# A change to a kernel

A Trainium2 kernel in raw Bass. Each change is traced through the code before it is run; then its result is given, and at the end why.

## The inputs

The reference program's inputs, by name, type and shape:

~~~text
x: float32 [3125, 128]
src: int32 [103125]
dst: int32 [103125]
edge_attr_64: float32 [103125, 64]
L0_gnn_W1: float32 [128, 128]
L0_gnn_b1: float32 [128]
L0_gnn_W2: float32 [128, 128]
L0_gnn_b2: float32 [128]
L1_gnn_W_in: float32 [128, 128]
L1_gnn_b_in: float32 [128]
L1_gnn_W_out: float32 [128, 128]
L1_gnn_b_out: float32 [128]
L1_gnn_w_ih: float32 [384, 256]
L1_gnn_w_hh: float32 [384, 128]
L1_gnn_b_ih: float32 [384]
L1_gnn_b_hh: float32 [384]
L2_gnn_u: float32 [64, 64]
L2_gnn_w1: float32 [256, 256]
L2_gnn_b1: float32 [256]
L2_gnn_w2: float32 [256, 256]
L2_gnn_b2: float32 [256]
L2_gnn_w3: float32 [256, 128]
L2_gnn_b3: float32 [128]
L3_gnn_Ws0: float32 [128, 256]
L3_gnn_Wn0: float32 [128, 256]
L3_gnn_b0: float32 [256]
L3_gnn_Ws1: float32 [256, 128]
L3_gnn_Wn1: float32 [256, 128]
L3_gnn_b1: float32 [128]
~~~

## The kernel

This version passes the check below. Parts that the changes do not touch are left out, as marked.

~~~python
from contextlib import ExitStack
import concourse.bass as bass
from concourse import mybir
F32 = mybir.dt.float32
F32R = mybir.dt.float32r
BF16 = mybir.dt.bfloat16
FP16 = mybir.dt.float16
U8 = mybir.dt.uint8
I32 = mybir.dt.int32
ALU = mybir.AluOpType
ACT = mybir.ActivationFunctionType
AX = mybir.AxisListType
N = 3125
E = 103125
D = 128
DE = 64
LO, HI = 125, 25
BW = 5
NBK = N // BW
# ... lines 20 to 29 left out
NE = N // EW
# ... lines 31 to 33 left out
EPP = E // LO
GE = 33
NG = E // GE
GP = EPP // GE
# ... lines 38 to 43 left out
CH = 392
NC = 8
NP = CH * NC
# ... lines 47 to 55 left out
assert LO * HI == N and EPP * LO == E and GP * GE == EPP and NBK * BW == N and NQ * QL == NBK and NE * EW == N and NGP * 2 - 1 == NE
def gnn_program(nc, x, src, dst, edge_attr, p, out):
    with ExitStack() as ctx:
        def sb(name, shape, dt):
            return ctx.enter_context(nc.sbuf_tensor(name, shape, dt))
        def sem(name):
            return ctx.enter_context(nc.semaphore(name))
# ... lines 63 to 65 left out
        rowb = sb("rowb", [D, NP], F32)
# ... lines 67 to 71 left out
        ident = sb("ident", [128, 128], F32)
# ... lines 73 to 77 left out
        tmp = sb("tmp", [D, 4, CH], F32)
        n_small = sb("n_small", [LO, 144], F32)
        dis_col = sb("dis_col", [LO, HI], F32)
        in_inv = sb("in_inv", [LO, HI], F32)
        out_inv = sb("out_inv", [LO, HI], F32)
        small = sb("small", [D, 16], F32)
        ones_bf = small[:, 11:12].bitcast(BF16)[:, 0:1]
        row_junk = tmp[:LO, :, :].rearrange("p a b -> p (a b)").bitcast(U8)[:, 0:NP]
        f_cur = sb("f_cur", [LO, 2, 2, D], F32R)
        dis_tmp = tmp[:LO, 3, 0:HI]
# ... lines 88 to 93 stand in the diff
        before = free[:, 0:GP * NS * 2].bitcast(BF16).rearrange("p (g b) -> p g b", g=GP)
        at_free = GP * NS * 2 + 700
        block_no = free[:, at_free:at_free + NS * 2].bitcast(FP16)
        last_dst = free[:, at_free + 2000:at_free + 2000 + GP * 4].bitcast(F32)
        unsorted = free[:, at_free + 4000:at_free + 4000 + EPP * 4].bitcast(F32)
        dst_i = free[:, at_free + 8000:at_free + 8000 + EPP * 4].bitcast(I32)
        dst_next = free[:, at_free + 12000:at_free + 12000 + EPP * 4].bitcast(I32)
        lists_i = f_hi[:, :, :].rearrange("p a b -> p (a b)").bitcast(I32)[:, 0:NQ * 2 * SLOTS]
# ... lines 102 to 111 left out
        rowb_bf = rowb[:, :].bitcast(BF16)
        tmp_f = tmp[:, :, :].rearrange("p a b -> p (a b)")
# ... lines 114 to 134 left out
        wt = {n: wl1[:, (i + 3) * D:(i + 4) * D] for i, n in enumerate(w_order)}
# ... lines 136 to 160 left out
        g_rows = tmp[:LO, 0, 0:2 * D]
        g_rows_r = f_cur[:, 0, :, :].rearrange("p a f -> p (a f)")
# ... lines 163 to 168 left out
        g_flag = small[0:1, 15:16].bitcast(I32)
        s = {n: sem(n) for n in (
            "edges_in x_in w_in const_made far_made tail_out table_out last_made starts_made idx_made pool_w dve_w act_w "
            "slots_clean list_made list_t list_kept lo_hot key_hot dst_hot unit_made unit_kept ea_made ea_kept deg_t "
            "deg_read raw_in raw_t raw_kept xt_made xt_kept f_hi_made f_lo_made nodes_made set_d_ready set_d_used "
            "set_a_ready set_a_used sum_kept fm_done fm_kept fm_more pre_made gate_h norm_t norm_var norm_sd norm_scale "
            "norm_za norm_zd norm_back xt_a xt_d g_redo row_made row_kept dis_ready in_ready out_ready row_counted "
            "pads_made y_made tile_conv tile_t tile_ev_a tile_ev_d f_cur_made rows_used tsum_kept gates_done gate_r gate_z "
# ... lines 177 to 188 stand in the diff
        def wait_stored(eng, k):
            eng.wait_ge(out_done[k % 3], 16 * (k // 3 + 1))
        class Count:
            def __init__(self):
                self.n = 0
            def next(self):
                self.n += 1
                return self.n
        def units_until(g):
            return sum(1 for u in UNITS if u[0] <= g)
# ... lines 199 to 202 left out
        def chunk(c):
            return slice(c * CH, (c + 1) * CH) if isinstance(c, int) else bass.ds(c * CH, CH)
# ... lines 205 to 218 left out
        GROUPS = [(g, min(4, HI - g)) for g in range(0, HI, 4)]
        NGR = len(GROUPS)
        NORM_BANK = ((2, 3, 4, 5, 6, 7, 2), (4, 5, 6, 4, 5, 6, 5), (5, 6, 7, 5, 6, 7, 2), (4, 5, 6, 7, 4, 5, 6))
        BACK_BANK = ((4, 5, 6, 7, 4, 5, 6), (7, 7, 7, 7, 7, 7, 7), (4, 5, 6, 7, 4, 5, 6))
        PARTS_OF = ((0, 3, 5, NGR), (0, 3, 5, NGR), (0, 3, 5, NGR), (0, 3, 5, NGR))
        ACT_SCALES = ((0, 1, 2, 3, 4, 5), (0, 1, 2), (3, 4), (0, 1, 2, 3, 4, 6))
        chunks_for = [-(-(g + n) * LO // CH) for g, n in GROUPS]
        def part_of(i, k):
            return max(p for p, first in enumerate(PARTS_OF[i][:-1]) if first <= k)
        def parts_until(i, part):
            return sum(len(b) - 1 for b in PARTS_OF[:i]) + part + 1
        def part_tiles(i, part):
            a, b = PARTS_OF[i][part], PARTS_OF[i][part + 1]
            return GROUPS[a][0], sum(GROUPS[b - 1])
        def n_place(i, part):
            g0, g1 = part_tiles(i, part)
            m = g1 - g0
            if i in (1, 2):
                two = 12 * (part % 2)
                return dict(stats=n_small[:, 0:6 * m].rearrange("p (h s) -> p h s", s=6), gap=in_inv[:, 0:m], sum=dis_col[:, 0:m],
                            var=n_small[:, 72:72 + m], sd=n_small[:, 84:84 + m],
                            scale=n_small[:, 96 + two:96 + two + m], shift=n_small[:, 120 + two:120 + two + m])
            whole = tmp[:LO, 3, :]
            places = {name: whole[:, (6 + j) * HI + g0:(6 + j) * HI + g1] for j, name in enumerate(("gap", "sum", "var", "sd", "scale", "shift"))}
            return dict(places, stats=whole[:, 6 * g0:6 * g1].rearrange("p (h s) -> p h s", s=6))
        def n_whole(name):
            j = ("gap", "sum", "var", "sd", "scale", "shift").index(name)
            return tmp[:LO, 3, (6 + j) * HI:(7 + j) * HI]
        def z_group(i, k):
            g, n = GROUPS[k]
# ... lines 249 to 256 left out
        def scaled_count(i, k):
            act_side = scaled_by_act(i, k)
            return sum(1 for a in range(i + 1) for b in range(NGR if a < i else k + 1) if scaled_by_act(a, b) == act_side)
# ... lines 260 to 263 left out
        def wait_back(eng, i, k):
            act_side = back_by_act(i, k)
            n = sum(1 for a in range(i + 1) for b in range(NGR if a < i else k + 1) if back_by_act(a, b) == act_side)
            eng.wait_ge(s["xt_a" if act_side else "xt_d"], n)
        def wait_back_all(eng, i, k=NGR - 1):
            for b in {k, max(k - 1, 0)}:
                wait_back(eng, i, b)
        def norm_columns(i, k, h):
            g, n = GROUPS[k]
            if i == 3 and n == 4:
                return wa[:, g * LO + h:(g + n) * LO:4]
            return wa[:, (g + h) * LO:(g + h + 1) * LO]
# ... lines 276 to 281 stand in the diff
        def rows_of_out(k):
            g, n = GROUPS[k]
            return out[g * LO:(g + n) * LO, :].rearrange("(p q) f -> p (q f)", q=n)
        def l2_hidden(st, c, m):
            return tmp[:, 2 * (c % 2) + m, :] if st else wb[:, chunk(2 * (c % 2) + m)]
# ... lines 287 to 292 stand in the diff
        def general_sources(pool, k, taken, after):
            source, target = GENERAL[k]
            with pool.If(taken):
                for name, value in after:
                    pool.wait_ge(s[name], value)
                nc.gpsimd.iota(node_no, pattern=[[1, NP]], base=0, channel_multiplier=0,
                               allow_small_or_imprecise_dtypes=True).then_inc(s["g_table_made"], 1)
                if isinstance(source, str):
                    nc.gpsimd.memset(g_rows[:, 0:D], 1.0).then_inc(s["g_table_made"], 1)
                else:
                    for part, f in enumerate((f_hi, f_lo)):
# ... lines 304 to 308 left out
                with pool.Fori(0, EPP) as j:
                    pool.wait_ge(s["g_used"], j + (EPP * k + 1))
                    pool.dma_start(g_key_i, target.rearrange("(p e) -> p e", p=LO)[:, bass.ds(j, 1)]).then_inc(g_loaded[k], 16)
                    if source == "attr":
                        pool.dma_start(g_rows[:, 0:DE],
                                       edge_attr.rearrange("(p e) f -> p (e f)", p=LO)[:, bass.ds(j * DE, DE)]).then_inc(g_rows_in[k], 16)
                    elif source != "ones":
                        pool.dma_start(g_idx, source.rearrange("(p e) -> p e", p=LO)[:, bass.ds(j, 1)]).then_inc(g_loaded[k], 16)
                        pool.wait_ge(g_loaded[k], j * 32 + 32)
                        pool.nop().then_inc(s["g_idx_seen"], 1)
                        nc.gpsimd.indirect_dma_start(g_rows, None, feat_d,
                                                     bass.IndirectOffsetOnAxis(g_idx, 0)).then_inc(g_rows_in[k], 16)
                pool.wait_ge(s["g_kept"], k + 1)
        def general_one_hots(dve, k, taken, keep):
            step = 16 if isinstance(GENERAL[k][0], str) else 32
            with dve.If(taken):
                dve.wait_ge(s["g_table_made"], 2 * k + 2)
                with dve.Fori(0, EPP) as j:
                    dve.wait_ge(g_loaded[k], j * step + step)
                    dve.wait_ge(s["g_used"], j + (EPP * k + 1))
                    nc.vector.tensor_copy(g_key, g_key_i).then_inc(s["g_key_made"], 1)
                    dve.wait_ge(s["g_key_made"], j + (EPP * k + 1))
# ... lines 331 to 337 stand in the diff
                last.then_inc(s["g_kept"], 1)
                dve.wait_ge(s["g_kept"], k + 1)
        def general_products(pe, k, taken, after):
            source = GENERAL[k][0]
            kind, rows = (F32, g_rows) if isinstance(source, str) else (F32R, g_rows_r)
            rows_of = {"attr": [slice(0, DE + 1)], "ones": [slice(0, D)]}.get(source if isinstance(source, str) else "", [slice(0, D), slice(D, 2 * D)])
            def column(j, first=False, final=False):
                pe.wait_ge(s["g_hot"], j + (EPP * k + 1))
# ... lines 346 to 352 stand in the diff
                                                start=first and i == 0, stop=final and i == len(rows_of) - 1)
                last.then_inc(s["g_used"], 1)
            with pe.If(taken):
                pe.wait_ge(s["g_table_made"], 2 * k + 2)
                for name, value in after:
                    pe.wait_ge(s[name], value)
                column(0, first=True)
                with pe.Fori(1, EPP - 1) as j:
                    column(j)
                column(EPP - 1, final=True)
# ... lines 363 to 367 left out
        def _(sp):
            sp.dma_start(dst_i[0:112, :], dst[0:112 * EPP].rearrange("(p e) -> p e", e=EPP)).then_inc(s["edges_in"], 16)
            sp.dma_start(dst_i[112:LO, :], dst[112 * EPP:E].rearrange("(p e) -> p e", e=EPP)).then_inc(s["edges_in"], 16)
            for k, ids in enumerate((dst, src)):
                for g0, g1 in ((0, BULK), (BULK, DIRECT)):
                    sp.dma_start(lists_d[g0:g1, k * SLOTS:(k + 1) * SLOTS],
                                 bass.AP(ids.tensor, GE * g0, ap=[[GE, g1 - g0], [1, SLOTS]])).then_inc(s["table_out"], 16)
            sp.wait_ge(s["starts_made"], 1)
            sp.wait_ge(s["slots_clean"], 1)
            for e in range(NE):
# ... lines 378 to 380 left out
                sp.dma_start(ea_in[e % RE][:, :, 0:DE], edge_attr[bass.ds(first, ECAP), :].rearrange("(p j) c -> p j c", j=TE)).then_inc(ea_ready[e % RE], 16)
                if e % 2 == 0:
                    sp.dma_start(dst_e[:, e % RE, :], dst[bass.ds(first, ECAP)].rearrange("(p j) -> p j", j=TE)).then_inc(dst_ready[e % RE], 16)
# ... lines 384 to 393 left out
                if e == X_FROM:
                    sp.wait_ge(s["fold_kept"], 2)
                if e >= X_FROM and (e - X_FROM) % 3 == 0 and (e - X_FROM) // 3 < HI:
                    h = (e - X_FROM) // 3
                    sp.dma_start(wa[:LO, h * D:(h + 1) * D], x[h * LO:(h + 1) * LO, :]).then_inc(s["x_in"], 16)
            taken = flag_of(sp)
            with sp.If(taken):
                sp.wait_ge(s["g_kept"], 1)
# ... lines 402 to 407 stand in the diff
            sp.dma_start(l2w1u, p["L2_gnn_w1"][D + DE:256, :]).then_inc(s["l2w_in"], 16)
            sp.dma_start(l2w3, p["L2_gnn_w3"].rearrange("(k p) n -> p k n", k=2)).then_inc(s["l2w_in"], 16)
            sp.wait_ge(s["gates_done"], 4 * NC - 2)
            sp.dma_start(l2w2, p["L2_gnn_w2"].rearrange("(k p) n -> p k n", k=2)).then_inc(s["l2w_in"], 16)
            sp.wait_ge(s["l2_y"], NC)
            sp.dma_start(ws0, p["L3_gnn_Ws0"]).then_inc(s["l3w_in"], 16)
            sp.dma_start(wn0, p["L3_gnn_Wn0"]).then_inc(s["l3w_in"], 16)
            sp.dma_start(ws1, p["L3_gnn_Ws1"].rearrange("(k p) n -> p k n", k=2)).then_inc(s["l3w_in"], 16)
            sp.dma_start(wn1, p["L3_gnn_Wn1"].rearrange("(k p) n -> p k n", k=2)).then_inc(s["l3w_in"], 16)
            for k, (g, n) in enumerate(GROUPS):
# ... lines 418 to 421 left out
            with sp.If(taken):
                sp.wait_ge(s["g_redo"], R_NODES + 8)
                for k, (g, n) in enumerate(GROUPS):
                    sp.dma_start(rows_of_out(k), wb[:LO, g * D:(g + n) * D]).then_inc(s["deg_again"], 16)
                sp.wait_ge(s["deg_again"], 39 + 16 * NGR)
        @block.gpsimd
        def _(pool):
# ... lines 429 to 431 left out
            nc.gpsimd.memset(ident[:, :], 0.0).then_inc(s["pool_w"], 1)
            nc.gpsimd.memset(ident_bf[:, :], 0.0).then_inc(s["pool_w"], 1)
            pool.wait_ge(s["pool_w"], 2)
            for m in (ident, ident_bf):
# ... lines 436 to 440 left out
            nc.gpsimd.memset(eaT[:, N:NP], 0.0).then_inc(s["pad_made"], 1)
# ... lines 442 to 453 left out
            for q in range(NQ):
                pool.wait_ge(s["idx_made"], q + 1)
                nc.gpsimd.indirect_dma_start(lists_i[:, q * 2 * SLOTS:(q + 1) * 2 * SLOTS], None, lists_d,
                                             bass.IndirectOffsetOnAxis(list_idx[:QL, q:q + 1], 0)).then_inc(list_in[q], 16)
            pool.wait_ge(s["flag_part"], 1)
            nc.gpsimd.memset(counts[:, :, N:NP], 0).then_inc(s["pad_made"], 1)
# ... lines 460 to 462 left out
            for k, c in enumerate((C_BIN, C_BOUT)):
# ... lines 464 to 468 left out
            for q in range(2):
                general_sources(pool, 1 + q, taken, [("sum_kept", NC * (q + 1)), ("row_counted", NC * (q + 1) + 1 - q), ("f_hi_made", NGR * (q + 1)), ("f_lo_made", NGR * (q + 1))])
            general_sources(pool, 3, taken, [("sum_kept", NC * 3), ("row_counted", HI)])
            pool.wait_ge(s["f_lo_made"], 3 * NGR)
            pool.wait_ge(s["f_hi_made"], 3 * NGR)
            def current(n, h, j):
                pool.wait_ge(s["rows_used"], n)
                for part, f in enumerate((f_hi, f_lo)):
                    tile = f[:, bass.ds(j, 1), :] if not isinstance(j, int) else f[:, j:j + 1, :]
# ... lines 478 to 487 left out
            for q in (3, 4):
                general_sources(pool, 3 + q, taken, [("sum_kept", NC * (q + 1)), ("f_hi_made", NGR * (q + 1)), ("f_lo_made", NGR * (q + 1))])
        @block.scalar
        def _(act):
            def col_load(c, ap, n):
                act.dma_start(cols[0:ap.shape[0] // n, c:c + n], ap.rearrange("(k p) -> p k", k=n)).then_inc(s["w_in"], 16)
            for k, ids in enumerate((dst, src)):
# ... lines 495 to 498 left out
            act.dma_start(dst_next[0:112, :], dst[1:112 * EPP + 1].rearrange("(p e) -> p e", e=EPP)).then_inc(s["next_in"], 16)
            act.dma_start(dst_next[112:LO - 1, :], dst[112 * EPP + 1:E - EPP + 1].rearrange("(p e) -> p e", e=EPP)).then_inc(s["next_in"], 16)
            act.dma_start(dst_next[LO - 1:LO, 0:EPP - 1], dst[E - EPP + 1:E].rearrange("(p e) -> p e", p=1)).then_inc(s["next_in"], 16)
            act.dma_start(dst_next[LO - 1:LO, EPP - 1:EPP], dst[E - 1:E].rearrange("(p e) -> p e", p=1)).then_inc(s["next_in"], 16)
            act.wait_ge(s["tail_out"], 64)
            for k in range(2):
                act.dma_start(lists_d[DIRECT:TROWS, k * SLOTS:(k + 1) * SLOTS],
                              bass.AP(tail_d.tensor, k * TAILP, ap=[[GE, TROWS - DIRECT], [1, SLOTS]])).then_inc(s["table_out"], 16)
# ... lines 507 to 521 left out
            nc.scalar.activation(small[:, 10:11], mean_w[:, :], ACT.Copy).then_inc(s["act_w"], 1)
            def keep_lists(q):
                for k, kept in enumerate((lo_list, key_list)):
                    act.wait_ge(s["list_t"], 2 * q + 2)
                    nc.scalar.activation(kept[:, q * QL:(q + 1) * QL, :],
                                         bank[7][:, :].bitcast(BF16)[:, k * 256:(k + 1) * 256].rearrange("p (j c) -> p c j", j=2)[:, 0:QL, :],
                                         ACT.Copy).then_inc(s["list_kept"], 1)
            def odd_list(e):
                first = act.value_load(starts_i[0:1, e:e + 1])
                act.dma_start(dst_e[:, e % RE, :], dst[bass.ds(first, ECAP)].rearrange("(p j) -> p j", j=TE)).then_inc(dst_ready[e % RE], 16)
            def keep_weights(step):
                if step < 3:
                    n = 4 if step < 2 else 1
                    act.wait_ge(s["raw_t"], step + 1)
                    nc.scalar.activation(wl1[:, (3 + 4 * step) * D:(3 + 4 * step + n) * D], bank[7][:, 0:n * D], ACT.Copy).then_inc(s["raw_kept"], 1)
                elif step == 3:
                    act.wait_ge(s["fold_made"], 1)
                    nc.scalar.activation(bias_f, bank[7][bias_rows, 0:3 * D], ACT.Copy).then_inc(s["bias_kept"], 1)
                else:
                    g, n = ((0, 4), (4, 2))[step - 4]
                    act.wait_ge(s["fold_made"], step - 2)
                    nc.scalar.activation(wl1[:, (3 + g) * D:(3 + g + n) * D], bank[7][:, 0:n * D], ACT.Copy).then_inc(s["fold_kept"], 1)
# ... lines 544 to 548 left out
            for g in range(NGP):
                for u, (ug, i, n) in enumerate(UNITS):
# ... lines 551 to 554 left out
                    nc.scalar.activation(counts[:, :, d0:d0 + n * BW],
                                         bank[u % UB][:LO, 0:n * BK].rearrange("p (d h) -> p h d", h=HI), ACT.Copy).then_inc(s["unit_kept"], 1)
# ... lines 557 to 560 left out
                nc.scalar.activation(eaT[0:DE + 1, 2 * g * EW:(2 * g + ne) * EW], bank[5 + g % 2][0:DE + 1, 0:ne * EW], ACT.Copy).then_inc(s["ea_kept"], 1)
# ... lines 562 to 568 left out
            nc.scalar.activation(dis_tmp[:, :], in_inv[:, :], ACT.Sqrt).then_inc(s["sqrt_made"], 1)
            taken = flag_of(act)
            with act.If(taken):
                act.wait_ge(s["in_ready"], 2)
                nc.scalar.activation(dis_tmp[:, :], in_inv[:, :], ACT.Sqrt).then_inc(s["sqrt_made"], 1)
            def first_high(k):
                g, n = GROUPS[k]
                act.wait_ge(s["nodes_made"], k + 1)
                nc.scalar.activation(f_hi[:, g:g + n, :], xs[:, g:g + n, :], ACT.Copy).then_inc(s["f_hi_made"], 1)
            def keep_x(i):
# ... lines 579 to 588 stand in the diff
                                     accum_out=out_inv[:, row]).then_inc(s["row_counted"], 1)
            def widen_set(q, pair, h, u, counting=True):
                c = pair * 2 + h
                m = h * 2 + u // 2
                act.wait_ge(s["set_a_used"], pair * 4 + (16 * q + m + 1))
                nc.scalar.activation(set_buffer(u, m), counts[:, SETS[u][0]:sum(SETS[u]), chunk(c)], ACT.Copy).then_inc(s["set_a_ready"], 1)
                if q < 3 and u == 3 and counting:
                    count_leaving(c + NC * q)
# ... lines 597 to 602 left out
            def upper_halves(i):
                for k, (g, n) in enumerate(GROUPS):
                    act.wait_ge(s["nodes_made"], (1, 2)[i == 4] * NGR + k + 1)
                    nc.scalar.activation(f_hi[:, g:g + n, :], bank[4 + k % 4][:LO, 0:n * D].rearrange("p (h f) -> p h f", h=n),
                                         ACT.Copy).then_inc(s["f_hi_made"], 1)
# ... lines 608 to 611 left out
            def scaled(i, k):
                g, n = GROUPS[k]
# ... lines 614 to 622 left out
            def keep_back(i, k):
                g, n = GROUPS[k]
                act.wait_ge(s["norm_back"], NGR * i + k + 1)
                nc.scalar.activation(xT[:, g * LO:(g + n) * LO], bank[BACK_BANK[i][k]][:, 0:n * LO], ACT.Copy).then_inc(s["xt_a"], 1)
            def high_part(i, k):
                g, n = GROUPS[k]
                wait_scaled(act, i, k)
                nc.scalar.activation(f_hi[:, g:g + n, :], z_group(i, k), ACT.Copy).then_inc(s["f_hi_made"], 1)
            act.wait_ge(s["pad_made"], 2)
            for k in range(3):
                first_high(k)
            widen_set(0, 0, 0, 1)
            for k in (3, 4):
                first_high(k)
# ... lines 637 to 646 stand in the diff
                if n:
                    act.wait_ge(s["row_counted"], n)
                count_leaving(r)
            for c in range(2, NC):
                widen_set(0, c // 2, c % 2, 1)
                widen_set(0, c // 2, c % 2, 3)
            act.wait_ge(s["w_in"], 14 * 16)
            for c in range(NC):
# ... lines 655 to 690 left out
            def keep_rows(half, j, par):
                for g in range(3):
                    n = t_group(half, g)[1]
                    act.wait_ge(s["tile_t"], t_done_count(half, j, g))
                    nc.scalar.activation(stage[:, t_row(par, g):t_row(par, g) + n * LO].rearrange("p (h l) -> p h l", h=n),
                                         t_bank(g, n), ACT.Copy).then_inc(s["tile_ev_a"], 1)
            for half in range(2):
                keep_rows(half, 0, 0)
                with act.Fori(0, HI // 2) as t:
                    keep_rows(half, t * 2 + 1, 1)
# ... lines 701 to 707 stand in the diff
                act.wait_ge(s["gates_done"], 4 * c + 1)
                if c >= 1:
                    act.wait_ge(s["gate_y"], c)
                nc.scalar.activation(tmp[:, 0, :], bank[0][:, 0:CH], ACT.Sigmoid, bias=cols[:, C_BR:C_BR + 1]).then_inc(s["gate_r"], 1)
                act.wait_ge(s["gates_done"], 4 * c + 2)
                nc.scalar.activation(tmp[:, 1, :], bank[1][:, 0:CH], ACT.Sigmoid, bias=cols[:, C_BZ:C_BZ + 1]).then_inc(s["gate_z"], 1)
                if c == 6:
                    scaled(1, 0)
# ... lines 716 to 720 left out
                nc.scalar.activation(tmp[:, 3, :], tmp[:, 2, :], ACT.Tanh, bias=cols[:, C_BIH + 2:C_BIH + 3]).then_inc(s["gate_n"], 1)
# ... lines 722 to 790 left out
        def _(dve):
# ... lines 792 to 812 left out
            dve.wait_ge(s["next_in"], 64)
# ... lines 814 to 869 left out
            nc.vector.memset(rowb[:, N:NP], 0.0).then_inc(s["pads_made"], 1)
            nc.vector.memset(xT[:, N:NP], 0.0).then_inc(s["pads_made"], 1)
            def conv(q, pair, off, u):
                m = off * 3 + u // 2
                dve.wait_ge(s["set_d_used"], pair * 6 + (24 * q + m + 1))
                nc.vector.tensor_copy(set_buffer(u, m), counts[:, SETS[u][0]:sum(SETS[u]), chunk(pair * 2 + off)]).then_inc(s["set_d_ready"], 1)
# ... lines 876 to 885 left out
            nc.vector.tensor_scalar(dis_col[:, :], deg, 1.0, None, ALU.min).then_inc(s["deg_read"], 1)
# ... lines 887 to 890 left out
            with dve.If(taken):
                dve.wait_ge(s["deg_again"], 32)
                dve.wait_ge(s["sqrt_made"], 1)
                nc.vector.tensor_scalar(in_inv[:, :], dis_col[:, :], 1.0, None, ALU.max).then_inc(s["deg_again"], 1)
                dve.wait_ge(s["deg_again"], 33)
                nc.vector.reciprocal(in_inv[:, :], in_inv[:, :]).then_inc(s["in_ready"], 1)
                nc.vector.tensor_scalar(dis_col[:, :], dis_col[:, :], 1.0, None, ALU.min).then_inc(s["deg_again"], 1)
                nc.vector.tensor_copy(set_buffer(0, 0), counts[:, SETS[0][0]:sum(SETS[0]), chunk(0)]).then_inc(s["deg_again"], 1)
                dve.wait_ge(s["deg_again"], 35)
                dve.wait_ge(s["sqrt_made"], 2)
            dve.wait_ge(s["deg_read"], 1)
            dve.wait_ge(s["sqrt_made"], 1)
            nc.vector.tensor_tensor(dis_col[:, :], dis_col[:, :], dis_tmp[:, :], ALU.mult).then_inc(s["dis_ready"], 1)
            dve.wait_ge(s["dis_ready"], 1)
            dve.wait_ge(s["x_in"], 16 * HI)
            def by_degree(k):
                g, n = GROUPS[k]
                nc.vector.tensor_tensor(xs[:, g:g + n, :], xn[:, g:g + n, :],
                                        dis_col[:, g:g + n].rearrange("p (h a) -> p h a", a=1).to_broadcast([LO, n, D]),
                                        ALU.mult).then_inc(s["nodes_made"], 1)
            def first_low(k):
                g, n = GROUPS[k]
# ... lines 913 to 930 left out
            def neighbour_sum(q, dest, more=None, then=None, unrolled=False, first_last=True, squared=False, early=None):
                def keep(pair, off):
                    c = pair * 2 + off
                    if squared:
                        nc.vector.tensor_tensor(rowb[:, chunk(c)], rowb[:, chunk(c)], rowb[:, chunk(c)], ALU.mult).then_inc(s["rowb_sq"], 1)
# ... lines 936 to 938 left out
                    nc.vector.tensor_tensor(kept, bank[off][:, 0:CH], rowb[:, chunk(c)], ALU.mult).then_inc(s["sum_kept"], 1)
                def body(pair, last):
                    for h in range(2):
                        if first_last or h or not isinstance(pair, int) or pair:
# ... lines 943 to 963 left out
            def lower_halves(i):
                for k, (g, n) in enumerate(GROUPS):
                    dve.wait_ge(s["f_hi_made"], i * NGR + k + 1)
                    nc.vector.tensor_tensor(f_lo[:, g:g + n, :], bank[4 + k % 4][:LO, 0:n * D].rearrange("p (h f) -> p h f", h=n),
                                            f_hi[:, g:g + n, :].bitcast(F32), ALU.subtract).then_inc(s["f_lo_made"], 1)
            def statistics(i, k):
                g, n = GROUPS[k]
                part = part_of(i, k)
                o = g - part_tiles(i, part)[0]
                dve.wait_ge(s["norm_t"], NGR * i + k + 1)
# ... lines 974 to 977 left out
            def variances(i, part):
# ... lines 979 to 982 left out
                nc.vector.tensor_tensor(n["sum"], even, odd, ALU.add)
# ... lines 984 to 988 left out
            def scales(i, part):
# ... lines 990 to 993 left out
                nc.vector.scalar_tensor_tensor(n["shift"], n["sum"], -0.5, n["scale"], ALU.mult, ALU.mult).then_inc(s["norm_scale"], 1)
            def scaled(i, k):
                g, n = GROUPS[k]
# ... lines 997 to 1005 left out
            def keep_back(i, k):
                g, n = GROUPS[k]
                dve.wait_ge(s["norm_back"], NGR * i + k + 1)
                nc.vector.tensor_copy(xT[:, g * LO:(g + n) * LO], bank[BACK_BANK[i][k]][:, 0:n * LO]).then_inc(s["xt_d"], 1)
            def low_part(i, q, k):
                g, n = GROUPS[k]
                dve.wait_ge(s["f_hi_made"], q * NGR + k + 1)
                nc.vector.tensor_tensor(f_lo[:, g:g + n, :], z_group(i, k), f_hi[:, g:g + n, :].bitcast(F32), ALU.subtract).then_inc(s["f_lo_made"], 1)
            def sum_times_factor(k, dest):
# ... lines 1015 to 1022 stand in the diff
                    dve.wait_ge(s["const_made"], 6)
                    for m, a in ((C_MIN, BIAS_AT), (C_MOUT, BIAS_AT + PARTS)):
                        nc.vector.tensor_reduce(cols[:, m:m + 1], ident[:, a:a + PARTS], AX.X, ALU.add)
                    nc.vector.tensor_reduce(cols[:, C_MID:C_MID + 1], ident[:, BIAS_AT:BIAS_AT + 2 * PARTS].rearrange("p (k n) -> p k n", k=2)[:, :, 1:3], AX.XY, ALU.add)
                    nc.vector.tensor_reduce(cols[:, C_LOW:C_LOW + 1], ident[:, BIAS_AT + 2:BIAS_AT + 2 * PARTS:PARTS], AX.X, ALU.add).then_inc(s["masks_made"], 1)
                if c in (2, 3):
                    dve.wait_ge(s["bias_kept"], 1)
                    dve.wait_ge(s["masks_made"], 1)
# ... lines 1031 to 1038 left out
            for c in range(NC):
                dve.wait_ge(s["fm_kept"], c + 1)
                nc.vector.tensor_tensor(wa[:, chunk(c)], wa[:, chunk(c)], rowb[:, chunk(c)], ALU.mult).then_inc(s["fm_more"], 1)
# ... lines 1042 to 1045 left out
            def general_with_input(c):
                nc.vector.tensor_tensor(wb[:, chunk(c)], bank[c][:, 0:CH], rowb[:, chunk(c)], ALU.mult).then_inc(s["g_redo"], 1)
# ... lines 1048 to 1060 left out
            def input_added(c):
                nc.vector.scalar_tensor_tensor(wa[:, chunk(c)], tmp[:, 2, :], cols[:, C_B2:C_B2 + 1], xT[:, chunk(c)], ALU.add, ALU.add).then_inc(s["y_made"], 1)
            neighbour_sum(1, lambda c: tmp[:, 2, :], input_added, 2, unrolled=True, early=first_norm)
            general_one_hots(dve, 2, taken, general_with_input)
            with dve.If(taken):
                nc.vector.tensor_copy(set_buffer(0, 0), counts[:, SETS[0][0]:sum(SETS[0]), chunk(0)]).then_inc(s["g_redo"], 1)
                dve.wait_ge(s["g_redo"], R_TILES)
                wait_scaled(dve, 0, 3)
                all_stats = tmp[:LO, 3, 0:6 * 20].rearrange("p (h s) -> p h s", s=6)
                gap, total, var, sd, scale, shift = (n_whole(name)[:, 0:20] for name in ("gap", "sum", "var", "sd", "scale", "shift"))
                for k, (g, n) in enumerate(GROUPS[0:5]):
# ... lines 1072 to 1088 left out
                for k, (g, n) in enumerate(GROUPS[0:4]):
# ... lines 1090 to 1120 left out
            nc.vector.tensor_scalar(edge_rows, rowb[bias_rows, :], cols[bias_rows, C_MIN:C_MIN + 1], None, ALU.mult).then_inc(s["edges_marked"], 1)
            for k in (1, 3, 5):
                keep_back(0, k)
            dve.wait_ge(s["norm_back"], NGR)
# ... lines 1125 to 1127 left out
            def tile_conv(half, j, par):
                hi0 = THALF[half][0]
                n = 12 + half
                at_j = slice(j * LO, j * LO + LO + 1) if isinstance(j, int) else bass.ds(j * LO, LO + 1)
# ... lines 1132 to 1145 left out
            for half in range(2):
                if half:
                    dve.wait_ge(s["tile_t"], t_done_count(0, HI - 1, 2))
                tile_conv(half, 0, 0)
                tile_conv(half, 1, 1)
                keep_rows(half, 0, 0)
                with dve.Fori(0, HI // 2 - 1) as t:
                    advance(half, t * 2 + 1, 1)
                    advance(half, t * 2 + 2, 0)
                advance(half, HI - 2, 1)
                keep_rows(half, HI - 1, 0)
# ... lines 1157 to 1163 stand in the diff
                for g, o in enumerate(spans_of):
                    last = nc.vector.tensor_tensor(wb[:, o], bank[g][:, 0:o.stop - o.start], wb[:, o], ALU.mult)
                last.then_inc(s["tsum_kept"], 1)
            nc.vector.memset(wb[:, N:NP], 0.0).then_inc(s["tsum_kept"], 1)
            general_one_hots(dve, 4, taken, lambda c: nc.vector.tensor_copy(wb[:, chunk(c)], bank[c][:, 0:CH]))
            with dve.If(taken):
                nc.vector.tensor_scalar(edge_rows, rowb[bias_rows, :], cols[bias_rows, C_MIN:C_MIN + 1], None, ALU.mult).then_inc(s["deg_again"], 1)
                dve.wait_ge(s["deg_again"], 36)
# ... lines 1172 to 1181 left out
            for c in range(NC):
                dve.wait_ge(s["gates_done"], 4 * c + 3)
                dve.wait_ge(s["gate_r"], c + 1)
                nc.vector.scalar_tensor_tensor(tmp[:, 2, :], bank[3][:, 0:CH], cols[:, C_BHH + 2:C_BHH + 3], tmp[:, 0, :], ALU.add, ALU.mult).then_inc(s["gate_h"], 1)
# ... lines 1186 to 1197 left out
                nc.vector.tensor_tensor(tmp[:, 2, :], tmp[:, 2, :], bank[2][:, 0:CH], ALU.add).then_inc(s["gate_t"], 1)
                dve.wait_ge(s["gate_n"], c + 1)
                dve.wait_ge(s["gate_z"], c + 1)
                nc.vector.tensor_tensor(tmp[:, 0, :], xT[:, chunk(c)], tmp[:, 3, :], ALU.subtract).then_inc(s["dve_w"], 1)
                dve.wait_ge(s["dve_w"], landed.next())
                nc.vector.tensor_tensor(tmp[:, 0, :], tmp[:, 0, :], tmp[:, 1, :], ALU.mult).then_inc(s["dve_w"], 1)
                dve.wait_ge(s["dve_w"], landed.next())
                nc.vector.tensor_tensor(tmp[:, 0, :], tmp[:, 0, :], tmp[:, 3, :], ALU.add).then_inc(s["dve_w"], 1)
                dve.wait_ge(s["dve_w"], landed.next())
                nc.vector.tensor_tensor(wa[:, chunk(c)], tmp[:, 0, :], xT[:, chunk(c)], ALU.add).then_inc(s["gate_y"], 1)
# ... lines 1208 to 1270 left out
            def general_with_state(c):
                nc.vector.tensor_tensor(wa[:, chunk(c)], bank[c][:, 0:CH], rowb[:, chunk(c)], ALU.mult).then_inc(s["g_redo"], 1)
# ... lines 1273 to 1289 left out
            def result(c):
                nc.vector.tensor_tensor(wa[:, chunk(c)], wa[:, chunk(c)], tmp[:, 1 + c % 2, :], ALU.add).then_inc(s["y_made"], 1)
            neighbour_sum(4, lambda c: tmp[:, 1 + c % 2, :], result, unrolled=True, early=own_part)
# ... lines 1293 to 1298 left out
            with dve.If(taken):
# ... lines 1300 to 1303 left out
                all_stats = tmp[:LO, 3, 0:6 * HI].rearrange("p (h s) -> p h s", s=6)
                for k, (g, n) in enumerate(GROUPS):
# ... lines 1306 to 1311 left out
                nc.vector.tensor_tensor(n_whole("sum"), even, odd, ALU.add)
# ... lines 1313 to 1320 left out
                nc.vector.scalar_tensor_tensor(n_whole("shift"), n_whole("sum"), -0.5, n_whole("scale"), ALU.mult, ALU.mult).then_inc(s["g_redo"], 1)
                dve.wait_ge(s["g_redo"], R_NODES + 7)
                for k, (g, n) in enumerate(GROUPS):
# ... lines 1324 to 1328 left out
        def _(pe):
# ... lines 1330 to 1351 left out
            def weights(step):
                if step < 3:
# ... lines 1354 to 1358 left out
                    for i in range(n):
                        last = nc.tensor.transpose(bank[7][:, i * D:(i + 1) * D], raw[:, 2 + 4 * step + i, :], ident[:, :])
# ... lines 1361 to 1376 left out
            def degrees(a, b):
                if a == 0:
                    pe.wait_ge(s["fold_kept"], 2)
                for h in range(a, b):
                    last = nc.tensor.transpose(bank[7][:LO, h:h + 1], eaT[DE:DE + 1, h * LO:(h + 1) * LO], ident[DE:DE + 1, DE:DE + 1])
                return last
            transpose_lists(0)
            for g in range(NGP):
# ... lines 1385 to 1387 left out
                for u, (ug, i, n) in enumerate(UNITS):
# ... lines 1389 to 1401 left out
                for k, e in enumerate(edge_blocks(g)):
# ... lines 1403 to 1417 left out
            general_products(pe, 0, taken, [("fold_kept", 2), ("bias_kept", 1), ("deg_read", 1)])
            def x_group(i):
                g, n = GROUPS[i]
                for h in range(n):
                    last = nc.tensor.transpose(bank[2 + i % 6][:, h * LO:(h + 1) * LO], xn[:, g + h, :], ident[:LO, :LO])
                last.then_inc(s["xt_made"], 1)
            pe.wait_ge(s["x_in"], 16 * HI)
            for i in range(NGR - 1):
# ... lines 1426 to 1431 stand in the diff
                        m = h * 3 + u // 2
                        pe.wait_ge(s["set_d_ready"], t * 6 + (24 * q + m + 1))
                    else:
                        m = h * 2 + u // 2
                        pe.wait_ge(s["set_a_ready"], t * 4 + (16 * q + m + 1))
                    if h == 0:
                        pe.wait_ge(s["f_lo_made"], q * NGR + (first + n - 1) // 4 + 1)
                    if u == 0:
                        wait_bank(q, t, h)
                    if u == 3 and between is not None:
                        between(t * 2 + h)
                    rhs = set_buffer(u, m)
                    for k in range(n):
                        mm(bank[h][:, 0:CH], f_hi[:, first + k, :], rhs[:, k, :], start=(first + k == 0), stop=False)
                        last = mm(bank[h][:, 0:CH], f_lo[:, first + k, :], rhs[:, k, :], start=False, stop=(first + k == HI - 1))
                    last.then_inc(s["set_a_used"] if u % 2 else s["set_d_used"], 1)
            def neighbour_sum(q):
                with pe.Fori(0, NC // 2) as t:
                    for h in range(2):
                        sum_chunk(q, t, h)
# ... lines 1452 to 1457 left out
            def node_tiles(i, emit):
                for k, (g, n) in enumerate(GROUPS):
                    if k >= 4:
                        pe.wait_ge(s["f_lo_made"], i * NGR + k - 3)
                    for h in range(n):
                        last = emit(bank[4 + k % 4][:LO, h * D:(h + 1) * D], slice((g + h) * LO, (g + h + 1) * LO))
                    last.then_inc(s["nodes_made"], 1)
            def spread(bnk, col, n):
# ... lines 1466 to 1483 stand in the diff
                earlier = [b for b in range(k) if NORM_BANK[i][b] == NORM_BANK[i][k]]
                if earlier:
                    wait_scaled(pe, i, earlier[-1])
                for h in range(n):
                    last = nc.tensor.transpose(bank[NORM_BANK[i][k]][:LO, h * D:(h + 1) * D], norm_columns(i, k, h), ident[:, :])
                last.then_inc(s["norm_t"], 1)
            def back_group(i, k):
                g, n = GROUPS[k]
                wait_scaled(pe, i, k)
                if i == 1 and k == 0:
                    pe.wait_ge(s["bu_made"], 1)
                earlier = [b for b in range(k) if BACK_BANK[i][b] == BACK_BANK[i][k]]
                if earlier:
                    wait_back(pe, i, earlier[-1])
                for h in range(n):
                    last = nc.tensor.transpose(bank[BACK_BANK[i][k]][:, h * LO:(h + 1) * LO], z_group(i, k)[:, h, :], ident[:LO, :LO])
# ... lines 1500 to 1506 stand in the diff
                if c < 2:
                    pe.wait_ge(s["sum_kept"], NC)
                if c >= 2:
                    pe.wait_ge(s["fm_kept"], c - 1)
                mm(bank[c % 2][:, 0:CH], wt["L0_gnn_W1"], wb[:, chunk(c)], start=True, stop=True).then_inc(s["fm_done"], 1)
            pe.wait_ge(s["fm_more"], NC)
            node_tiles(1, lambda o, n: mm(o, wa[:, n], wt["L0_gnn_W2"], start=True, stop=True))
            def transposed_values(c):
# ... lines 1515 to 1517 left out
            for c in range(NC):
                sum_chunk(1, c // 2, c % 2, transposed_values)
            general_products(pe, 2, taken, [("sum_kept", 2 * NC), ("norm_scale", 2), ("norm_za", scaled_count(0, 3))])
            with pe.If(taken):
                pe.wait_ge(s["g_redo"], NC + 1)
                for k, (g, n) in enumerate(GROUPS[0:5]):
                    for h in range(n):
                        last = nc.tensor.transpose(bank[NORM_BANK[0][k]][:LO, h * D:(h + 1) * D], norm_columns(0, k, h), ident[:, :])
# ... lines 1526 to 1531 left out
            for k in range(NGR):
                back_group(0, k)
            wait_back_all(pe, 0)
            pe.wait_ge(s["f_lo_made"], 3 * NGR)
# ... lines 1536 to 1558 left out
            for half in range(2):
# ... lines 1560 to 1570 left out
                for g in range(THALF[half][1]):
                    hi, n = t_group(half, g)
                    spread(out_row[g], out_inv[:, hi:hi + n], n).then_inc(s["row_made"], 1)
# ... lines 1574 to 1663 left out
            for k in range(NGR):
                back_group(2, k)
            pe.wait_ge(s["l3w_in"], 64)
            for c in range(NC):
                pe.wait_ge(s["sum_kept"], 4 * NC)
                wait_back_all(pe, 2, min(((c + 1) * CH - 1) // (4 * LO), NGR - 1))
# ... lines 1670 to 1692 left out
            for c in range(NC):
                sum_chunk(4, c // 2, c % 2, between)
# ... lines 1695 to 1697 left out
            with pe.If(taken):
# ... lines 1699 to 1701 left out
                for k, (g, n) in enumerate(GROUPS):
                    for h in range(n):
                        last = nc.tensor.transpose(bank[k][:LO, h * D:(h + 1) * D], norm_columns(3, k, h), ident[:, :])
# ... lines 1705 to 1710 left out
def kernel(**inputs):
# ... lines 1712 to 1717 left out
    for name in _INS:
        a = _np.ascontiguousarray(inputs[name])
        arrays[f"in_{name}"] = a
        args[name] = nc.dram_tensor(f"in_{name}", a.shape, _mybir.dt.from_np(a.dtype), kind="ExternalInput").ap()
    out = nc.dram_tensor("out", (N, D), F32, kind="ExternalOutput").ap()
# ... lines 1723 to 1725 left out
~~~

## The check

Each version is built for the chip and then run in the instruction-level simulator with its race detector on. The run must end, and the outputs must be finite and agree with the reference within bounds. A version can fail by a data race, a semaphore race, a deadlock, NaN or inf, wrong values, a read of memory that it has not written, or a refusal by the build. The simulator fills memory that was never written with NaN and refuses most reads of bytes that still belong to an earlier tile.

## Change 1, to the kernel above

~~~diff
--- before.py
+++ after.py
@@ -88,6 +88,7 @@
         bank = [ctx.enter_context(nc.psum_tensor(f"bank{i}", [128, 512], F32)) for i in range(8)]
         feat_d = nc.dram_tensor("feat_d", [N, 2 * D], F32).ap()
         deg_d = nc.dram_tensor("deg_d", [NP], F32).ap()
+        row_d = nc.dram_tensor("row_d", [N], F32).ap()
         lists_d = nc.dram_tensor("lists_d", [TROWS, 2 * SLOTS], I32).ap()
         tail_d = nc.dram_tensor("tail_d", [2, TAILP], I32).ap()
         free = counts[:, :, :].rearrange("p a b -> p (a b)")
@@ -177,12 +178,12 @@
             "gate_t gate_n gate_y l2w_in l2_bias l2_h1 l2_a1 l2_h2 l2_a2 l2_y l3_h l3_hk l3_y pad_made l3w_in rowb_sq "
             "bias_w_made bias_kept bias_split fold_made fold_kept masks_made edges_marked ind_made l2_b1 l2_b2 bu_made "
             "flag_part flag_made g_table_made g_key_made g_hot g_used g_kept deg_again g_idx_seen before_made before_summed "
-            "next_in sqrt_made"
+            "next_in sqrt_made row_out g_rounded"
         ).split()}
         g_loaded = [sem(f"g_loaded{k}") for k in range(8)]
-        g_rounded = [sem(f"g_rounded{k}") for k in range(8)]
         g_rows_in = [sem(f"g_rows_in{k}") for k in range(8)]
         out_done = [sem(f"out_done{b}") for b in range(3)]
+        row_in = [sem(f"row_in{k}") for k in range(2)]
         list_in = [sem(f"list_in{q}") for q in range(NQ)]
         dst_ready = [sem(f"dst_ready{r}") for r in range(RE)]
         ea_ready = [sem(f"ea_ready{r}") for r in range(RE)]
@@ -276,6 +277,8 @@
         R_TILES = NC + 1 + 5
         deg = bank[7][:LO, 0:HI]
         xn = wa[:LO, :].rearrange("p (h f) -> p h f", h=HI)
+        row_turned = tmp[:HI, 1, 0:LO]
+        ROW_PIECES = ((0, 2 * CH), (2 * CH, N))
         xs = wb[:LO, :].rearrange("p (h f) -> p h f", h=HI)
         R_SUMS = R_TILES + 8 + NC
         R_NODES = R_SUMS + 2 * NC + NGR
@@ -287,6 +290,8 @@
         ctx.enter_context(nc.allow_non_contiguous_dma(reason="columns of biases and of per-node counts: a few KB"))
         block = ctx.enter_context(nc.Block())
         GENERAL = (("attr", dst), (src, dst), (src, dst), (src, dst), ("ones", src), (dst, src), (src, dst), (src, dst))
+        def rounded_before(k):
+            return sum(1 for source, target in GENERAL[:k] if not isinstance(source, str))
         def flag_of(eng):
             eng.wait_ge(s["flag_made"], 2)
             return eng.value_load(g_flag, min_val=0, max_val=1)
@@ -331,7 +336,7 @@
                     nc.vector.tensor_scalar(one_hot, node_no.bitcast(F32), g_key, None, ALU.is_equal).then_inc(s["g_hot"], 1)
                     if step == 32:
                         dve.wait_ge(g_rows_in[k], j * 16 + 48)
-                        nc.vector.tensor_copy(g_rows_r, g_rows).then_inc(g_rounded[k], 1)
+                        nc.vector.tensor_copy(g_rows_r, g_rows).then_inc(s["g_rounded"], 1)
                 dve.wait_ge(s["g_used"], EPP * (k + 1) + 1)
                 for c in range(NC):
                     last = keep(c)
@@ -346,7 +351,7 @@
                 if source == "attr":
                     pe.wait_ge(g_rows_in[k], j * 16 + 16)
                 elif source != "ones":
-                    pe.wait_ge(g_rounded[k], j + 1)
+                    pe.wait_ge(s["g_rounded"], j + (EPP * rounded_before(k) + 1))
                 for i, f in enumerate(rows_of):
                     for c in range(NC):
                         last = nc.tensor.matmul(bank[c][0:f.stop - f.start, 0:CH], rows[:, f], one_hot[:, chunk(c)].bitcast(kind),
@@ -402,6 +407,11 @@
                 sp.dma_start(deg_d.rearrange("(a n) -> a n", a=1), eaT[DE:DE + 1, :]).then_inc(s["deg_again"], 16)
                 sp.wait_ge(s["deg_again"], 16)
                 sp.dma_start(dis_col[:, :], deg_d[0:N].rearrange("(h l) -> l h", l=LO)).then_inc(s["deg_again"], 16)
+            sp.wait_ge(s["row_kept"], 1)
+            sp.dma_start(row_d.rearrange("(h l) -> h l", l=LO), row_turned).then_inc(s["row_out"], 16)
+            sp.wait_ge(s["row_out"], 16)
+            for k, (a, b) in enumerate(ROW_PIECES):
+                sp.dma_start(rowb[:, a:b], bass.AP(row_d.tensor, a, ap=[[0, D], [1, b - a]])).then_inc(row_in[k], 16)
             sp.wait_ge(s["y_made"], NC)
             sp.dma_start(l2w1x, p["L2_gnn_w1"][0:D, :]).then_inc(s["l2w_in"], 16)
             sp.dma_start(l2w1a, p["L2_gnn_w1"][D:D + DE, :]).then_inc(s["l2w_in"], 16)
@@ -579,10 +589,6 @@
                 g, n = GROUPS[i]
                 act.wait_ge(s["xt_made"], i + 1)
                 nc.scalar.activation(xT[:, g * LO:(g + n) * LO], bank[2 + i % 6][:, 0:n * LO], ACT.Copy).then_inc(s["xt_kept"], 1)
-            def keep_row(k):
-                g, n = GROUPS[k]
-                act.wait_ge(s["row_made"], k + 1)
-                nc.scalar.activation(rowb[:, g * LO:(g + n) * LO], bank[3 + k % 5][:, 0:n * LO], ACT.Copy).then_inc(s["row_kept"], 1)
             def count_leaving(r):
                 row = slice(r, r + 1) if isinstance(r, int) else bass.ds(r, 1)
                 nc.scalar.activation(row_junk, counts[:, row, :].rearrange("p a n -> p (a n)"), ACT.Copy,
@@ -637,10 +643,10 @@
             widen_set(0, 0, 0, 3, False)
             for k in (5, 6):
                 first_high(k)
+            act.wait_ge(s["row_made"], 1)
+            nc.scalar.activation(row_turned, bank[1][:HI, 0:LO], ACT.Copy).then_inc(s["row_kept"], 1)
             for i in range(NGR):
                 keep_x(i)
-            for k in range(NGR):
-                keep_row(k)
             widen_set(0, 0, 1, 1, False)
             widen_set(0, 0, 1, 3, False)
             for n, r in enumerate((HI - 1, 0, 1)):
@@ -701,7 +707,7 @@
                     keep_rows(half, t * 2 + 2, 0)
                 for g in range(THALF[half][1]):
                     hi, n = t_group(half, g)
-                    act.wait_ge(s["row_made"], NGR + 3 * half + g + 1)
+                    act.wait_ge(s["row_made"], 1 + 3 * half + g + 1)
                     nc.scalar.activation(wb[:, hi * LO:(hi + n) * LO], out_row[g][:, 0:n * LO], ACT.Copy).then_inc(s["row_kept"], 1)
             nc.scalar.activation(small[:, 1:2], mean_w[:, :], ACT.Sigmoid)
             for c in range(NC):
@@ -1015,8 +1021,9 @@
                 general_one_hots(dve, k, taken,
                                  lambda c: nc.vector.tensor_tensor(dest[:, chunk(c)], bank[c][:, 0:CH], rowb[:, chunk(c)], ALU.mult))
             def row_there(c):
+                if c % 2 == 0 and c < 4:
+                    dve.wait_ge(row_in[c // 2], 16)
                 if c == 0:
-                    dve.wait_ge(s["row_kept"], NGR)
                     dve.wait_ge(s["pads_made"], 2)
             def masks_and_biases(c):
                 if c == 0:
@@ -1157,7 +1164,7 @@
                 dve.wait_ge(s["rows_used"], HI * (half + 1) + 2)
                 spans_of = [slice(hi * LO, (hi + n) * LO) for hi, n in (t_group(half, g) for g in range(THALF[half][1]))]
                 for g, o in enumerate(spans_of):
-                    dve.wait_ge(s["row_kept"], NGR + 3 * half + g + 1)
+                    dve.wait_ge(s["row_kept"], 1 + 3 * half + g + 1)
                     nc.vector.scalar_tensor_tensor(edge_rows[:, o], wb[bias_rows, o], cols[bias_rows, C_MOUT:C_MOUT + 1],
                                                    edge_rows[:, o], ALU.mult, ALU.add).then_inc(s["edges_marked"], 1)
                 dve.wait_ge(s["edges_marked"], 4 + 4 * half)
@@ -1426,6 +1433,8 @@
                 if i == 5:
                     pe.wait_ge(s["deg_read"], 1)
                 x_group(i)
+            pe.wait_ge(s["dis_ready"], 1)
+            nc.tensor.transpose(bank[1][:HI, 0:LO], dis_col[:, :], ident[:LO, :LO]).then_inc(s["row_made"], 1)
             def sum_chunk(q, t, h, between=None):
                 for u, (first, n) in enumerate(SETS):
                     if u % 2 == 0:
@@ -1466,18 +1475,10 @@
                 for h in range(n):
                     last = mm(bnk[:, h * LO:(h + 1) * LO], col[:, h:h + 1].to_broadcast([LO, D]), ident[:LO, :LO], start=True, stop=True)
                 return last
-            def x_and_row(c):
-                if c:
-                    return
-                pe.wait_ge(s["xt_kept"], 1)
-                x_group(NGR - 1)
-                pe.wait_ge(s["dis_ready"], 1)
-                for k, (g, n) in enumerate(GROUPS):
-                    if k < 5:
-                        pe.wait_ge(s["xt_kept"], k + 2)
-                    else:
-                        pe.wait_ge(s["row_kept"], k - 4)
-                    spread(bank[3 + k % 5], dis_col[:, g:g + n], n).then_inc(s["row_made"], 1)
+            def last_x(c):
+                if c == 0:
+                    pe.wait_ge(s["xt_kept"], 1)
+                    x_group(NGR - 1)
             def node_group(i, k, name, value):
                 g, n = GROUPS[k]
                 pe.wait_ge(s[name], value)
@@ -1500,7 +1501,9 @@
                 last.then_inc(s["norm_back"], 1)
             pe.wait_ge(s["w_in"], 14 * 16)
             for c in range(NC):
-                sum_chunk(0, c // 2, c % 2, x_and_row)
+                if c == 1:
+                    pe.wait_ge(s["row_kept"], 1)
+                sum_chunk(0, c // 2, c % 2, last_x)
             general_products(pe, 1, taken, [("sum_kept", NC)])
             for c in range(NC):
                 pe.wait_ge(s["sum_kept"], c + 1 if c < NC - 2 else NC)
~~~

### Trace

1. The hunks, in order.
   - `row_d`: new DRAM tensor, [3125] F32.
   - Semaphores: eight `g_rounded{k}` become one `g_rounded`. `row_out` and two `row_in` are added, so 8 go and 4 come.
   - `row_turned = tmp[:HI, 1, 0:LO]`; `ROW_PIECES` = (0,784), (784,3125).
   - `rounded_before(k)`: counts non-string sources before k.
   - DVE increments and PE waits on the shared `g_rounded`.
   - SP: wait `row_kept`, store `row_turned` to `row_d`, wait `row_out`, broadcast into `rowb` in two pieces.
   - ACT: `keep_row` and its 7 calls go. One copy from `bank[1][:HI, 0:LO]` to `row_turned` comes in.
   - ACT and DVE: base `NGR` becomes 1 in the later `row_made`/`row_kept` waits.
   - DVE `row_there`: waits `row_in[0]` at c=0 and `row_in[1]` at c=2.
   - PE: a transpose of `dis_col` into bank 1. `x_and_row` becomes `last_x`, with a `row_kept` wait before chunk 1.

2. `g_rounded`. EPP = 103125/125 = 825. The non-string sources are k=1,2,3,5,6,7, so `rounded_before` gives 0,1,2 for k=1,2,3 and 3,4,5 for k=5,6,7.
   - k=1: waits 1, 2, ... 825. DVE adds one per column, 825 in all.
   - k=2: the first wait is 0+825+1 = 826, met by the first copy of k=2. A middle column, j=400, waits for 1226.
   - k=5: the first wait is 3·825+1 = 2476. k=3 ended at 2475 and k=4 ("ones", step 16) adds none.
   - k=7, j=824: 824+4125+1 = 4950, the total.
   Only DVE increments it. With the flag clear, neither side enters its If. The counts close.

3. PE transpose. `nc.tensor.transpose(bank[1][:HI, 0:LO], dis_col[:, :], ident[:LO, :LO])` takes [125,25] to [25,125], F32, 500 bytes in one bank. Does bank 1 still have an ACT reader from the units? The unit evacuations come earlier on ACT than the activation that increments `sqrt_made`. DVE waits `sqrt_made` before the multiply that gives `dis_ready`, and PE waits `dis_ready`. Chunk 0 uses bank 0. Chunk 1 uses bank 1, and PE has `if c == 1: pe.wait_ge(s["row_kept"], 1)` before it. The ACT read of bank 1 is thus over before the overwrite.

4. Can the handshake stall? ACT reaches `act.wait_ge(s["row_made"], 1)` after `first_high(6)`, which needs `nodes_made` from DVE, itself after `dis_ready` and `x_in`. PE's transpose needs `dis_ready`, `x_in` and six `x_group` calls into banks 2 to 7. None of those printed calls needs `row_kept`. ACT's `keep_x(6)` needs the seventh `xt_made`, given by `last_x` at c=0, u=3. That call waits for `xt_kept` 1, from `keep_x(0)`, and needs sets 0 to 3 of chunk 0, whose ACT parts (u=1 and u=3) were widened before the row copy. No cycle appears.

5. Row contents. `dis_col[l, h]` goes to `row_turned[h, l]`, and `row_d` holds it at h·125+l, which is the node order. The source pattern `[[0, D], [1, b - a]]` repeats it on 128 partitions. The pieces cover 0..783 and 784..3124, and the DVE memset covers `rowb[:, N:NP]`, which is disjoint. Chunks 0 and 1 end at 784 and need piece 0; chunk 2 starts at 784 and waits for piece 1. SP waits for the full 16 of `row_out` before it reads `row_d`, which is the completion the Trainium skill's DMA page requires of a DMA that reads what another wrote. The reload is ordered.

6. Lifetime of `row_turned`. It is slice 1 of `tmp` [128, 4, 392] F32: byte 1568 of the row onward, 500 bytes, so bytes 1568..2067 of partitions 0..24. Who else writes these bytes? `row_junk = tmp[:LO, :, :].rearrange(...).bitcast(U8)[:, 0:NP]` is NP = 392·8 = 3136 bytes, i.e. bytes 0..3135 of partitions 0..124. That covers slices 0 and 1 entirely, all of `row_turned` included.

7. When is `row_junk` written? `count_leaving(r)` does `nc.scalar.activation(row_junk, counts[:, row, :]..., ACT.Copy, accum_out=...)`. The ACT order after the change is:
   - row copy into `row_turned`, then `row_kept` 1;
   - `keep_x(0..6)`, each waiting only `xt_made`;
   - `widen_set(0, 0, 1, 1, False)` and `widen_set(0, 0, 1, 3, False)`, waiting `set_a_used` 3 and 4;
   - `count_leaving(24)` with n=0 and no wait, then rows 0 and 1 behind `row_counted` 1 and 2.
   On SP, `row_kept` ≥ 1 releases the DMA that reads `row_turned`, and its completion is `row_out` 16.

8. Does any wait order the DMA's read before `count_leaving(24)`? In the printed code `row_out` is waited for only by SP itself. `row_in` is waited for by DVE in `row_there`, used for the sums kept out of banks 0 and 1. Could ACT inherit that through PE? `xt_made` 7 comes from PE in chunk 0, behind `xt_kept` 1. `set_a_used` 3 and 4 are PE increments: at most early chunk work, and PE's own added wait is on `row_kept`, an ACT increment. Chunk 0 and the first two sets of chunk 1 do not need DVE to have kept a sum. `set_a_used` 3 and 4 therefore carry nothing about SP's DMA, and `row_counted` is ACT's own. The suspicion stays open.

9. Would timing hide it? The DMA page puts about 2 µs of fixed time on a transfer, and the semaphore wait on SP orders only SP. Seven copies and two widenings may take longer, but no semaphore connects the read's end to the overwrite. A detector that goes by ordering sees an ACT write and a DMA read of the same SBUF bytes with nothing between them. Had the junk landed first, the row would hold count bytes.

10. Remaining counts. The later ACT `row_made` waits are 2.. for half 0 and 5.. for half 1, on top of a single earlier increment. DVE `row_kept` uses the same base, and the printed PE increments agree. Whether omitted lines use the old base of 7 cannot be told. In `rowb`, the earlier bf16 use lies in omitted lines, but SP's write comes behind PE, DVE and ACT through `row_kept`.

11. Weighing. The `g_rounded` merge, bank 1, piece boundaries and base counts hold. The fault met first is the unordered pair: SP's DMA reading `tmp[:25, 1, 0:125]` against ACT's `count_leaving(HI - 1)` writing `row_junk` over it. It lies on the normal path in every run, flag clear or set. The forecast is a data race report; wrong values would follow only on a schedule where the write wins.

Verdict before the run: it fails with a data race (chance of passing: 5 in 100).

### Result

The version failed with a data race.

~~~text
RaceCondition: Single-core race (core 0)
WRITE(tmp) without proper synchronization with prior op READ(tmp) that updates row_out to 16, but this WRITE only waited on row_out >= 0. The prior op is SDMA packets on HWDGE queue of SP (qSPDynamicHW) engines 0,1,2,3,4 (#227 on engine 0).
Prior Instruction I-1296 :  SP DMACopy wait:S[row_kept]>=1 out=[dt.float32@row_d_set:[[125, 25], [1, 125]]] in=[dt.float32@tmp_set+392:[[1568, 25], [1, 125]]] queue=qSPDynamicHW mode=Copy oob_is_err=True cce_op=AluOpType.bypass single_packet=False ant_dge_precooked=True  update:S[row_out]+=16
Current Instruction I-2697 : ACT Activation out=[dt.uint8@tmp_set:[[6272, 125], [1, 3136]], dt.float32@out_inv_set+24:[[25, 125], [1, 1]]] in=[dt.uint8@counts_set+75264:[[78400, 125], [1, 3136]], 0, 1, 0] func=ActivationFunctionType.Copy  update:S[row_counted]++1
~~~

## Trying a fix

Steps 6 to 8 found this fault. I-1296 is SP's store of `row_turned` from `tmp_set+392`, updating `row_out` to 16; I-2697 is `count_leaving(HI - 1)`, whose 3136-byte `row_junk` covers it with `row_out >= 0`. ACT has to wait for 16 first.

~~~diff
--- before.py
+++ after.py
@@ -650,4 +650,5 @@
             widen_set(0, 0, 1, 1, False)
             widen_set(0, 0, 1, 3, False)
+            act.wait_ge(s["row_out"], 16)
             for n, r in enumerate((HI - 1, 0, 1)):
                 if n:
~~~

The wait puts the whole DMA read before the first `row_junk` write, and ACT's queue order covers the later ones. SP's store needs only `row_kept` 1, which ACT has already given, and earlier input loads, so no cycle appears. `row_out` gets no other increment, and its count and all buffers stay as they are. The remaining risk is a second fault hidden behind this one, such as a use of `rowb` or `tmp` in left-out lines. Chance of passing: 87 in 100.

The patched version passed the check.

The run confirms that a wait for all 16 of `row_out` is enough; the patched version was not run on a chip. The patch cures the fault. It gives up the overlap of the store with ACT's counting. The forecast says the store needs "only `row_kept` 1" and input loads, but SP also passes `sp.wait_ge(s["fold_kept"], 2)` and, when taken, `sp.wait_ge(s["g_kept"], 1)` before it.

## Why change 1 failed

A buffer that a DMA reads stays in use until the DMA's completion, and each later engine write to those bytes needs an order after it; here that is an order after the full completion count, directly or through other waits. A later DMA's write is ordered after an earlier DMA's read without such a wait only within one ring. An increment that released the DMA, here `row_kept`, says nothing of its end. The rule comes from the message and the code; the Trainium skill's DMA page agrees that only the full 16 shows the transfer done.

Before the change `keep_row` copied straight from PSUM to `rowb`, so no DMA read `tmp` there. A chip could store junk bytes as factors if the read is late; not run there.

The trace in hindsight. The forecast was right, by the real cause; steps 6 to 8 decided it. Recounted: 1568 and 3136 bytes, `set_a_used` 3 and 4, and 4950 roundings all hold. Step 8 rested partly on a guess, since some of PE's and DVE's waits are left out; the message settles that nothing is inherited. Step 9's delay is only an estimate. The patched version's pass agrees with steps 3 to 5 and 10 on bank 1 and the `row_kept` base, as far as the check reaches.

To carry over. When a change parks data in a scratch slice for a DMA to read, work out in bytes every alias of that scratch, junk outputs of accumulating instructions included, and find a wait, or a chain of waits, that puts each later engine write to those bytes after the DMA's completion.
